# A change to a kernel

A Trainium2 kernel in raw Bass. Each change is traced through the code before it is run; then its result is given, and at the end why.

## The kernel

This version passes the check below. Parts that the changes do not touch are left out, as marked.

~~~python
from contextlib import ExitStack
import concourse.bass as bass
from concourse import mybir
F32 = mybir.dt.float32
BF16 = mybir.dt.bfloat16
ACT = mybir.ActivationFunctionType
ALU = mybir.AluOpType
AX = mybir.AxisListType
P = 128
NSEQ, S, D = 16, 512, 128
NT = S // P
EPS = 1e-5
MASKED = -1e30
E0 = 8
HID = 512
NC = HID // P
LAT = 64
BUCKETS = 32
BIASW = P + S
# ... lines 20 to 25 left out
NH, DH = 16, 8
# ... lines 27 to 32 left out
PARAMS1 = [
    ("wq", D), ("wqs", D), ("wk", D), ("wks", D), ("wv", D), ("wo", D),
    ("ga", E1 + E1 * RANK), ("gate_b", NT * E1), ("wi", HID), ("wi_b", NC), ("wof", HID),
# ... lines 36 to 42 stand in the diff
    for name, width in fields:
        out[name] = (at, width)
        at += width
    return out, at
def past(value):
    return not isinstance(value, int) or value > 0
class Seq:
    def __init__(self, quo, par, n):
        self.quo, self.par, self.n = quo, par, n
        self.i = quo * n + par
    def back(self, k):
        m = self.par - k
        return Seq(self.quo + m // self.n, m % self.n, self.n)
class Chain:
    def __init__(self, sem, steps, passed):
        self.sem, self.steps, self.passed = sem, steps, passed
    def begin(self, eng, s):
        self.eng, self.base, self.n = eng, s.i * self.steps, 0
    def step(self, ins):
        self.n += 1
        ins.then_inc(self.sem, 1)
        self.eng.wait_ge(self.sem, self.base + self.n)
        if not isinstance(self.base, int):
            self.eng.sem_inc(self.passed, 1)
    def last(self, ins):
        self.n += 1
        ins.then_inc(self.sem, 1)
    def end(self):
        assert self.n == self.steps, (self.n, self.steps)
def over_sequences(eng, turn, n, stages):
    last = NSEQ + stages - 1
# ... lines 74 to 84 left out
def layer0(nc, resid, x_d, prm0_d, cst0_d, cst, skew_d, for_layer1, passed):
    with ExitStack() as ctx:
        sem = lambda n: ctx.enter_context(nc.semaphore(n))
        sb = lambda n, shape, dt=F32: ctx.enter_context(nc.sbuf_tensor("l0_" + n, shape, dt))
# ... lines 89 to 91 left out
        prm = lambda n: prm_t[:, at0[n][0]:at0[n][0] + at0[n][1]]
        cst0 = lambda n: cst_t[:, atc[n][0]:atc[n][0] + atc[n][1]]
        identf = cst("ident")
        identb, selb = sb("identb0", [P, P], BF16), sb("selb", [64, HID], BF16)
        w1f, w2f = sb("w1f", [P, HID]), sb("w2f", [P, NC, D])
        bias, rows, tab = sb("bias", [P, S]), sb("bias_rows", [P, BIASW]), sb("table_cols", [BUCKETS, P])
        with ExitStack() as sctx:
# ... lines 99 to 102 left out
            ps = sctx.enter_context(nc.psum_tensor("fold_ps", [P, 4, 512], F32))
            block = sctx.enter_context(nc.Block())
            @block.sync
            def _(sp):
                sp.dma_start(cst_t[:, :], cst0_d).then_inc(params_in, 16)
                sp.wait_ge(scaled, 2)
                sp.dma_start(skew_d[:, :], rows[:, :]).then_inc(skew_out, 16)
# ... lines 110 to 120 left out
            def _(pool):
                pool.wait_ge(skew_in, 16)
                nc.gpsimd.affine_select(out=bias[:, :], in_=bias[:, :], compare_op=ALU.is_ge, fill=MASKED,
                                        base=0, pattern=[[1, S]], channel_multiplier=-1).then_inc(bias_ok, 1)
# ... lines 125 to 170 left out
        psum = lambda n: ctx.enter_context(nc.psum_tensor(n, [P, 512], F32))
        X, Y = psum("X"), psum("Y")
        G = [psum("G0"), psum("G1")]
        Z = [psum("Z0"), psum("Z1")]
        BC = [psum("BC0"), psum("BC1")]
        x_in = [sem("x_in0"), sem("x_in1")]
        const_ok, rstd_ok, xn_ok = sem("const_ok"), sem("rstd_ok"), sem("xn_ok")
# ... lines 178 to 182 left out
        y_ps, x1_ok, clamp_ok, sq_ok = sem("y_ps"), sem("x1_ok"), sem("clamp_ok"), sem("sq_ok")
# ... lines 184 to 316 left out
        def _(pe):
# ... lines 318 to 329 left out
            def scores(a, kb, bank, lo):
                w = S - kb * P
                pe.matmul(bank[:, lo:lo + w], kT[:, kb * P:(kb + 1) * P], qT[:, kb * P:S], start=True, stop=True
                          ).then_inc(sim_ps, 1)
# ... lines 334 to 359 left out
            def turn(pe, s, on):
# ... lines 361 to 416 left out
                for t in range(NT):
                    if on[2]:
                        output(b, t)
                    if t == 0 and on[0]:
                        pe.wait_ge(xn_ok, s.i + 1)
# ... lines 422 to 425 left out
                        mm.then_inc(xT_ps, 1)
            over_sequences(pe, turn, 2, 3)
        @block.vector
        def _(dve):
            dve.wait_ge(const_ok, 6)
            def gating(a, k):
# ... lines 432 to 439 left out
                if k == 1:
                    tt(pair_sums[:, :, 0:3], grp[:, :, 0:3], grp[:, :, 1:4], ALU.add)
                    tt(pair_sums[:, :, 3:5], grp[:, :, 0:2], grp[:, :, 2:4], ALU.add)
                    last = tt(pair_sums[:, :, 5:6], grp[:, :, 0:1], grp[:, :, 3:4], ALU.add)
                if k == 2:
                    last = red(top_s[:, :], pair_sums[:, :, :], AX.X, ALU.max)
                if k == 3:
                    ts = top_s[:, :].rearrange("p (t g) -> p t g", g=2)
                    tt(in_group[:, :, 0:1], ts[:, :, 0:1], ts[:, :, 1:2], ALU.is_ge)
                    last = tt(in_group[:, :, 1:2], ts[:, :, 0:1], ts[:, :, 1:2], ALU.is_lt)
                if k == 4:
                    last = tt(grp, grp, in_group[:, :, :].rearrange("p t g -> p (t g)").unsqueeze(2)
                              .to_broadcast([P, 2 * NT, E0 // 2]), ALU.mult)
                if k == 5:
# ... lines 454 to 456 left out
                    last = tt(ties[:, :, :, :], other, own, ALU.is_ge)
                flat = lambda m: m[:, :, :, :].rearrange("p t e f -> p (t e f)")
                if k == 6:
                    last = tt(flat(ties), flat(ties), cst0("before"), ALU.mult)
                if k == 7:
                    last = tt(flat(above), flat(above), flat(ties), ALU.max)
                if k == 8:
                    last = red(rank[:, :, :], above[:, :, :, :], AX.X, ALU.add)
                if k == 9:
                    last = nc.vector.scalar_tensor_tensor(out=picked[:, :, 0:E0], in0=rank[:, :, :], scalar=1.5,
                                                          in1=score, op0=ALU.is_lt, op1=ALU.mult)
                if k == 10:
                    last = red(gsum[:, :], picked[:, :, :], AX.X, ALU.add)
                if k == 11:
                    last = nc.vector.reciprocal(gsum[:, :], gsum[:, :])
                if k == 12:
# ... lines 473 to 476 left out
                    last = tt(parts(0), picked[:, :, 0:E0], inverse, ALU.mult)
                if k == 13:
                    tt(gate_r[:, :, :], gate_w[:, :, :], parts(0), ALU.subtract)
                    last = tt(parts(1), gate_w[:, :, :], parts(0), ALU.subtract)
                last.then_inc(gate_step, 1)
            def gating_end(a):
                dve.wait_ge(gate_step, GATING * (a.i + 1))
                nc.vector.tensor_tensor(w3[:, :, 2 * E0:3 * E0], gate_r[:, :, :], w3[:, :, E0:2 * E0], ALU.subtract
                                        ).then_inc(w3_ok, 1)
# ... lines 486 to 493 stand in the diff
                else:
                    dve.wait_ge(poly_ok, POLY * a.i + 3 * (i - 1) + u + 1)
                nc.vector.scalar_tensor_tensor(out=t, in0=fac[:, i, c:c + w], scalar=ERF_FACTORS[i][1],
                                               in1=(t if i else wsc[:, c:c + w]), op0=ALU.add, op1=ALU.mult
# ... lines 498 to 504 left out
            def biased(a, u):
                for kb, c, w in KB:
                    if UNITS[u][0] <= c < UNITS[u][0] + UNITS[u][1]:
                        dve.wait_ge(sim_ps, 4 * a.i + (1, 3, 4)[u])
                        last = nc.vector.scalar_tensor_tensor(
                            out=wsc[:, c:c + w], in0=Z[u % 2][:, c - UNITS[u][0]:c - UNITS[u][0] + w],
                            scalar=1.0 / (S * STD2), in1=bias[:, 0:w], op0=ALU.mult, op1=ALU.add)
                last.then_inc(z_ok, 1)
# ... lines 513 to 517 left out
            def normalise(s, x, tiles):
# ... lines 519 to 521 left out
                for t in tiles:
                    last = nc.vector.tensor_scalar(xn[:, s.par, t, :], x[:, t, :], mv[:, t, 0:1], rstd[:, t:t + 1],
                                                   ALU.subtract, ALU.mult)
                if t == NT - 1:
                    last.then_inc(xn_ok, 1)
            def turn(dve, s, on):
                a, b = s.back(1), s.back(2)
                if on[0]:
# ... lines 530 to 532 left out
                    for t in range(NT):
                        last = nc.vector.bn_stats(st6[:, t, :], x[:, t, :])
                    ln_chain.step(last)
                    if past(s.i):
                        dve.wait_ge(rstd_ok, s.i)
                        dve.sem_inc(passed, 1)
# ... lines 539 to 542 left out
                if on[1]:
# ... lines 544 to 546 left out
                    nc.vector.scalar_tensor_tensor(out=uq[:, :], in0=G[(9 * a.par) % 2][:, :], scalar=prm("bqk"),
                                                   in1=sigq[:, :], op0=ALU.add, op1=ALU.mult).then_inc(uq_ok, 1)
                if on[2]:
                    scaled(b, 0)
                if on[1]:
# ... lines 552 to 559 left out
                    nc.vector.tensor_tensor(vt[:, :], X[:, :], prm("bv"), ALU.add).then_inc(vt_ok, 1)
# ... lines 561 to 595 left out
                if on[0]:
# ... lines 597 to 599 left out
                    nc.vector.tensor_copy(xnT[:, s.par, :], X[:, :]).then_inc(xT_ok, 1)
# ... lines 601 to 604 left out
                if on[2]:
                    dve.wait_ge(y_ps, b.i + 1)
                    xb = resid[:, bass.ds(b.i * S, S)]
                    nc.vector.tensor_tensor(xb, xb, Y[:, :], ALU.add).then_inc(x1_ok, 1)
            over_sequences(dve, turn, 2, 3)
            dve.wait_ge(x1_ok, NSEQ)
def layer1(nc, resid, cst, prm, cst1, out_d, scratch, passed):
# ... lines 612 to 638 stand in the diff
        set_ok, dset_ok, rstd_ok, xn_ok = sem("set_ok"), sem("dset_ok"), sem("rstd_ok"), sem("xn_ok")
        xT_ps, xT_ok, q_ps, k_ps, rope_ok, v_ps, v_ok = (sem("xT_ps"), sem("xT_ok"), sem("q_ps"), sem("k_ps"),
                                                         sem("rope_ok"), sem("v_ps"), sem("v_ok"))
# ... lines 642 to 657 stand in the diff
                  [(0, 2, 0, 0), (0, 0, 0, 384), (1, 2, 1, 0), (1, 0, 1, 384)],
                  [(2, 2, 0, 0), (2, 0, 0, 384), (3, 2, 1, 0), (3, 0, 1, 384)],
                  [(h, 1, h % 2, 256 * (h // 2)) for h in range(4)]]
        TUNITS = [[(h, 0, 0, 0), (h, 1, 1, 0), (h, 3, 1, 384)] for h in range(4)]
        TUNITS.append([(h, 2, h % 2, 256 * (h // 2)) for h in range(4)])
        UN = len(TUNITS)
        ECOL = {(h, kb): unit * 1024 + bank * 512 + col
                for unit, blocks in enumerate(TUNITS) for h, kb, bank, col in blocks}
        LAG = 5
        def quad_of(j, t, u, on):
            return (t, j - 1, on[3]) if j else (u, 3, on[4])
        def value_quad_of(j, t, u, on):
            return [(u, 2, on[4]), (u, 3, on[4]), (t, 0, on[3]), (t, 1, on[3])][j]
# ... lines 671 to 676 stand in the diff
                    sp.wait_ge(x2_ok, v.i + 1)
                    sp.sem_inc(passed, 1)
                    sp.dma_start(out_d[bass.ds(v.i, 1), :, :].rearrange("s (t p) d -> p (s t) d", p=P),
                                 resid[:, bass.ds(v.i * S, S)].rearrange("p (t d) -> p t d", d=D)).then_inc(stored, 16)
                if on[3]:
                    sp.wait_ge(mT_ok, t.i + 1)
                    sp.sem_inc(passed, 1)
                    if past(32 * t.i):
                        sp.wait_ge(m_in, 32 * t.i)
                        sp.sem_inc(passed, 1)
                    sp.dma_start(m_d[t.par], mT[:, :]).then_inc(m_out, 16)
                    sp.wait_ge(m_out, 16 * (t.i + 1))
                    sp.sem_inc(passed, 1)
                    for half in range(2):
                        rows = m_d[t.par].rearrange("(m g f) n -> f m g n", m=3, f=2)[half]
                        sp.dma_start(Q[64 * half + ROWS:64 * half + ROWS + 3, t.par, :, :], rows).then_inc(m_in, 16)
                if on[4]:
# ... lines 694 to 700 stand in the diff
                    for side in range(2):
# ... lines 702 to 708 stand in the diff
                        sp.sem_inc(passed, 1)
                    for side, (stack, order) in enumerate(((Q, QPART), (K, KPART))):
                        for slot, part in enumerate(order):
                            for half in range(2):
                                lo = 64 * half + slot * DH
                                rows = qk_d[a.par, side, part].rearrange("(g f d) n -> f d g n", f=2, d=DH)[half]
                                sp.dma_start(stack[lo:lo + DH, a.par, :, :], rows).then_inc(stack_in, 16)
                if on[4]:
                    store_heads(sp, u, 3)
                    for r in range(2):
                        sp.wait_ge(o_out[r], 16 * 2 * (u.i + 1))
                        sp.sem_inc(passed, 1)
                    if past(u.i):
                        sp.wait_ge(normed_ok, u.i)
                        sp.sem_inc(passed, 1)
                    if past(u.i):
                        sp.wait_ge(rec_ok, u.i)
                        sp.sem_inc(passed, 1)
                    o = o_d[u.par].rearrange("(h r) n -> h r n", r=32)
                    sp.dma_start(heads[:, :], o[:, 0:DH, :]).then_inc(o_in, 16)
                    sp.dma_start(denom[:, :], o[:, DH, :].rearrange("h (b n) -> h b n", b=8)).then_inc(o_in, 16)
                    sp.wait_ge(rec_ok, u.i + 1)
                    sp.sem_inc(passed, 1)
# ... lines 732 to 738 stand in the diff
                    store_heads(sp, t, 1)
            def store_heads(sp, seq, q):
                sp.wait_ge(avs_ok, 4 * seq.i + q + 1)
                sp.sem_inc(passed, 1)
                sp.dma_start(o_d[seq.par, q * P:(q + 1) * P, :], avs[:, q % 2, :]).then_inc(o_out[q % 2], 16)
# ... lines 744 to 746 left out
        def _(pool):
            nc.gpsimd.memset(halfneg[:, :], -0.5).then_inc(set_ok, 1)
            nc.gpsimd.memset(low[:, :, :], 0.0).then_inc(set_ok, 1)
            nc.gpsimd.memset(V[:, :, :, :, :], 0.0).then_inc(set_ok, 1)
# ... lines 751 to 775 stand in the diff
                    pool_chain.begin(pool, s)
# ... lines 777 to 792 stand in the diff
            def turn(act, s, on):
                a, t, u = s.back(1), s.back(3), s.back(4)
                for k in range(4 * UN):
# ... lines 796 to 808 stand in the diff
                            act.wait_ge(hid_ps, NC * a.i)
                        nc.scalar.activation(xnT[:, :], X[:, :], ACT.Copy).then_inc(xT_ok, 1)
                    if k == 2 and on[3]:
                        act.wait_ge(mT_ps, t.i + 1)
                        if past(16 * t.i):
                            act.wait_ge(m_out, 16 * t.i)
                        nc.scalar.activation(mT[:, :], X[0:3 * NH, 0:S // 2].bitcast(BF16), ACT.Copy).then_inc(mT_ok, 1)
                    if k == 8 and on[1]:
                        act.wait_ge(low_ps, a.i + 1)
                        nc.scalar.activation(lowT[:, :], X[:, :], ACT.Copy).then_inc(lowT_ok, 1)
# ... lines 819 to 825 left out
                    if n == 4:
                        seq, q, live = value_quad_of(j, t, u, on)
                        if live:
                            act.wait_ge(av_ps, 4 * seq.i + q + 1)
                            if past(16 * (2 * seq.i + q // 2)):
                                act.wait_ge(o_out[q % 2], 16 * (2 * seq.i + q // 2))
                            nc.scalar.activation(avs[:, q % 2, :], AVB[:, :], ACT.Copy).then_inc(avs_ok, 1)
            over_sequences(act, turn, 3, LAG)
# ... lines 834 to 868 stand in the diff
                w = S - kb * P
                for h in range(4):
                    c = ECOL[(h, kb)]
                    mm = pe.matmul(AVB[32 * h:32 * h + 32, kb * P:S], V[:, t.par, kb, 4 * q + h, :], E[:, buf, c:c + w],
                                   start=(kb == 0), stop=(kb == NT - 1))
                if kb == NT - 1:
                    mm.then_inc(av_ps, 1)
            def general(k, a, t, u, on):
                if k == 0 and on[1]:
                    pe.wait_ge(xn_ok, a.i + 1)
                    if past(a.i):
                        pe.wait_ge(ffn_ok, a.i)
                    for i in range(NT):
                        mm = pe.transpose(X[:, i * P:(i + 1) * P], xn[:, i, :], identf)
                    mm.then_inc(xT_ps, 1)
                if k in (1, 3) and on[1]:
# ... lines 885 to 893 left out
                    for g in range(2):
                        mm = pe.matmul(G[g][:, :], prm(names[g]), xnT[:, :], start=True, stop=True)
                    mm.then_inc(q_ps if k == 1 else k_ps, 1)
                if k == 2 and on[3]:
                    pe.wait_ge(max_chain.sem, max_chain.steps * (t.i + 1))
                    pe.sem_inc(passed, 1)
                    if on[1]:
                        pe.wait_ge(xT_ok, a.i + 1)
                        pe.sem_inc(passed, 1)
                    pe.wait_ge(ffn_ok, 1)
                    pe.sem_inc(passed, 1)
                    for i in range(NT):
                        mm = pe.transpose(X[0:3 * NH, 0:S // 2].bitcast(BF16)[:, i * P:(i + 1) * P], mparts[:, i, :],
                                          identb[:, :])
                    mm.then_inc(mT_ps, 1)
                if k == 5 and on[1]:
                    if on[3]:
                        pe.wait_ge(mT_ok, t.i + 1)
                    for i in range(NT):
                        mm = pe.matmul(X[:, i * 40:(i + 1) * 40], xnT[:, i * P:(i + 1) * P], prm("ga"),
                                       start=True, stop=True)
                    mm.then_inc(ga_ps, 1)
                if k == 8 and on[1]:
                    pe.wait_ge(top_chain.sem, top_chain.steps * (a.i + 1))
                    for i in range(NT):
                        mm = pe.transpose(X[:, i * P:(i + 1) * P], low[:, i, :], identf)
                    mm.then_inc(low_ps, 1)
                if k == 9 and on[1]:
                    pe.wait_ge(lowT_ok, a.i + 1)
                    for i in range(NT):
                        mm = pe.matmul(X[:, i * P:(i + 1) * P], xnT[:, i * P:(i + 1) * P], prm("wv"),
                                       start=True, stop=True)
                    mm.then_inc(v_ps, 1)
# ... lines 927 to 939 left out
                if 14 <= k < 14 + NT and on[1]:
# ... lines 941 to 944 left out
                    for c in range(NC):
                        mm = pe.matmul(X[:, i * P:(i + 1) * P], hid[:, c, i * P:(i + 1) * P],
                                       prm("wof")[:, c * D:(c + 1) * D], start=(c == 0), stop=(c == NC - 1))
                    if i == NT - 1:
                        mm.then_inc(ffn_ps, 1)
                if k == 18 and on[4]:
                    pe.wait_ge(normed_ok, u.i + 1)
                    if on[1]:
                        pe.wait_ge(hid_ok, NC * (a.i + 1))
                    for i in range(NT):
                        mm = pe.matmul(G[0][:, i * P:(i + 1) * P], normed[:, i * P:(i + 1) * P], prm("wo"),
                                       start=True, stop=True)
                    mm.then_inc(wo_ps, 1)
            def turn(pe, s, on):
# ... lines 959 to 970 stand in the diff
                            values(seq, q, n, (j + 1) % 2)
# ... lines 972 to 1016 stand in the diff
                ch, tt = top_chain, nc.vector.tensor_tensor
                te = lambda k: gl[:, k, :].rearrange("p (t e) -> p t e", e=E1)
                per_t = gl[:, 3, 0:NT].unsqueeze(2).to_broadcast([P, NT, E1])
                ga = X[:, 0:NT * 40].rearrange("p (t c) -> p t c", c=40)
                ch.begin(dve, a)
                dve.wait_ge(ga_ps, a.i + 1)
                ch.step(tt(te(0), ga[:, :, 0:E1], prm("gate_b").rearrange("p (t e) -> p t e", e=E1), ALU.add))
                ch.step(nc.vector.tensor_reduce(gl[:, 3, 0:NT], te(0), AX.X, ALU.max))
                ch.step(tt(te(1), te(0), per_t, ALU.is_equal))
# ... lines 1026 to 1030 left out
                ch.last(tt(low[:, :, 0:E1 * RANK].rearrange("p t (e r) -> p t e r", r=RANK),
                           ga[:, :, E1:40].rearrange("p t (e r) -> p t e r", r=RANK),
                           te(2).unsqueeze(3).to_broadcast([P, NT, E1, RANK]), ALU.mult))
                ch.end()
            def turn(dve, s, on):
                a, m, u = s.back(1), s.back(2), s.back(4)
                if on[0]:
# ... lines 1038 to 1047 stand in the diff
                        ln_chain.step(last)
                        if past(s.i):
                            dve.wait_ge(rstd_ok, s.i)
                            dve.sem_inc(passed, 1)
                        for t in range(NT):
                            last = nc.vector.bn_aggr(mv[:, t, :], st6[:, t, :])
                        ln_chain.last(last)
                        ln_chain.end()
                    if k == 9 and on[1]:
                        dve.wait_ge(v_ps, a.i + 1)
                        if past(4 * (a.i - 2)):
                            dve.wait_ge(av_ps, 4 * (a.i - 2))
                        nc.vector.tensor_copy(V[:, a.par, :, :, 0:DH],
# ... lines 1061 to 1072 stand in the diff
                        for t in range(NT):
                            last = nc.vector.tensor_scalar(xn[:, t, :], x[:, t, :], mv[:, t, 0:1], rstd[:, t:t + 1],
                                                           ALU.subtract, ALU.mult)
                        last.then_inc(xn_ok, 1)
                    if k == 18 and on[1]:
                        xa = resid[:, bass.ds(a.i * S, S)]
                        dve.wait_ge(ffn_ps, a.i + 1)
                        dve.wait_ge(biased_ok, a.i + 1)
                        nc.vector.tensor_tensor(xa, xa, X[:, :], ALU.add).then_inc(ffn_ok, 1)
                    if k == 19 and on[4]:
                        xu = resid[:, bass.ds(u.i * S, S)]
# ... lines 1084 to 1091 stand in the diff
        self.tile, self.dram = tile, dram
        self.at, _ = offsets(fields)
    def __call__(self, name):
        a, w = self.at[name]
        return self.tile[:, a:a + w]
def program(nc, x_d, prm0_d, cst0_d, cst_d, prm1_d, cst1_d, out_d):
# ... lines 1098 to 1104 stand in the diff
            return Fields(ctx.enter_context(nc.sbuf_tensor(name, [P, w], F32)), dram, table)
        resid = ctx.enter_context(nc.sbuf_tensor("resid", [P, NSEQ * S], F32))
        cst = fields("consts_sb", cst_d, CONSTS)
        prm1, cst1 = fields("params1_sb", prm1_d, PARAMS1), fields("consts1_sb", cst1_d, CONSTS1)
        layer0(nc, resid, x_d, prm0_d, cst0_d, cst, skew_d, (prm1, cst1), passed)
        layer1(nc, resid, cst, prm1, cst1, out_d, scratch, passed)
def pack(np, fields, values, rows=P):
    at, width = offsets(fields)
    out = np.zeros((rows, width), np.float32)
# ... lines 1114 to 1143 left out
        "wo_b": tiled(v["L1_ffn_wo_b"], NT), "lora_b": B,
    })
def constants(np):
# ... lines 1147 to 1151 left out
    r, h = np.arange(3 * E0)[:, None], np.arange(HID)[None, :]
    sel = (h // LAT == r % E0).astype(np.float32)
    e = np.arange(E0)
    before = np.broadcast_to(np.tile((e[None, :] < e[:, None]).reshape(-1), NT), (P, NT * E0 * E0))
    c0 = pack(np, CONSTS0, {"hot": hot, "sel": sel, "ones": np.ones((P, P), np.float32), "before": before})
    c = pack(np, CONSTS, {"ident": np.eye(P, dtype=np.float32),
                          "order": np.broadcast_to(np.tile(np.arange(E0, 0, -1), NT), (P, NT * E0))})
    freq = (1.0 / np.float32(10000.0) ** (np.arange(0, DH, 2, dtype=np.float32) / DH)).astype(np.float32)
    angle = np.tile(np.repeat(freq, 2), NH)[:, None] * np.arange(S, dtype=np.float32)[None, :]
# ... lines 1161 to 1168 stand in the diff
    import concourse.bacc as bacc
    from concourse.bass_utils import run_bass_kernel_spmd
    v = {n: np.asarray(a) for n, a in inputs.items()}
    c0, c, c1 = constants(np)
    arrays = {"x": np.ascontiguousarray(v["L0_attn_x"]), "params0": layout0(np, v), "consts0": c0, "consts": c,
              "params1": layout1(np, v), "consts1": c1}
    nc = bacc.Bacc("TRN2", target_bir_lowering=False, num_devices=1)
    args = [nc.dram_tensor(n, a.shape, F32, kind="ExternalInput").ap() for n, a in arrays.items()]
# ... lines 1177 to 1180 left out
~~~

## The check

Each version is built for the chip and then run in the instruction-level simulator with its race detector on. The run must end, and the outputs must be finite and agree with the reference within bounds. A version can fail by a data race, a semaphore race, a deadlock, NaN or inf, wrong values, a read of memory that it has not written, or a refusal by the build. The simulator fills memory that was never written with NaN and refuses most reads of bytes that still belong to an earlier tile.

## Change 1, to the kernel above

~~~diff
--- before.py
+++ after.py
@@ -36,7 +36,7 @@
     ("wo_b", S), ("lora_b", HID),
 ]
 CONSTS0 = [("hot", BIASW), ("sel", HID), ("ones", P), ("before", NT * E0 * E0)]
-CONSTS1 = [("cos", S), ("sin", S), ("mask_qk", P), ("mask_kq", P)]
+CONSTS1 = [("cos", S), ("sin", S), ("mask_qk", P)]
 CONSTS = [("ident", P), ("order", NT * E0)]
 def offsets(fields):
     at, out = 0, {}
@@ -486,8 +486,7 @@
             def polynomial(a, i, u):
                 c, w = UNITS[u]
                 t = att[:, a.par, c:c + w]
-                if past(6 * a.i + 4 + i):
-                    dve.wait_ge(sq_ok, 6 * a.i + 4 + i)
+                dve.wait_ge(sq_ok, 6 * a.i + 4 + i)
                 if i == 0:
                     if past(a.i - 1):
                         dve.wait_ge(y_ps, a.i - 1)
@@ -612,27 +611,28 @@
     QPART, KPART = (0, 0, 0, 1, 1, 2), (0, 1, 2, 0, 1, 0)
     ROWS = 6 * DH
     SCALE = DH ** -0.5
-    qk_d, m_d, o_d, r_d = scratch
+    qk_d, m_d, o_d, r_d, ones_d = scratch
     with ExitStack() as ctx:
         sem = lambda n: ctx.enter_context(nc.semaphore("b_" + n))
         sb = lambda n, shape, dt=F32: ctx.enter_context(nc.sbuf_tensor("l1_" + n, shape, dt))
         identf = cst("ident")
         identb = sb("identb", [P, P], BF16)
-        mask_qk, mask_kq = sb("mask_qk", [P, P], BF16), sb("mask_kq", [P, P], BF16)
+        mask_qk, ones_row = sb("mask_qk", [P, P], BF16), sb("ones_row", [1, S], BF16)
         Q, K = sb("Q", [P, 3, NH // 2, S], BF16), sb("K", [P, 3, NH // 2, S], BF16)
         V = sb("V", [P, 3, NT, NH, 32])
         E = sb("E", [P, 2, 5120])
         xn, xnT = sb("xn", [P, NT, D]), sb("xnT", [P, S])
         rope = sb("rope", [P, 2, 2, S])
-        parts = sb("parts", [P, 2, 3, S], BF16)
+        parts, rest = sb("parts", [P, 2, 3, S], BF16), sb("rest", [P, 2, S])
         hid = sb("hid", [P, NC, S])
         low, lowT = sb("low", [P, NT, P]), sb("lowT", [P, S])
         gl = sb("gl", [P, 4, NT * E1])
         st6, mv, rstd, halfneg = sb("st6", [P, NT, 6]), sb("mv", [P, NT, 2]), sb("rstd", [P, NT]), sb("halfneg", [P, NT])
-        negmax, mparts, mT = sb("negmax", [P, NT, NH]), sb("mparts", [P, NT, 3 * NH], BF16), sb("mT", [3 * NH, S], BF16)
+        negmax, maxrest = sb("negmax", [P, 3, NT, NH]), sb("maxrest", [P, NT, NH])
+        mparts, mT = sb("mparts", [P, NT, 3 * NH], BF16), sb("mT", [3 * NH, S], BF16)
         avs = sb("avs", [P, 2, S])
-        heads, denom, recip, spread, normed = (sb("heads", [P, S]), sb("denom", [P, S // 8]), sb("recip", [P, S // 8]),
-                                               sb("spread", [P, S]), sb("normed", [P, S]))
+        heads, denom, recip, normed = (sb("heads", [P, S]), sb("denom", [P, S // 8]), sb("recip", [P, S // 8]),
+                                       sb("normed", [P, S]))
         psum = lambda n, shape: ctx.enter_context(nc.psum_tensor("l1_" + n, shape, F32))
         MB, TB = psum("MB", [P, 2, 512]), psum("TB", [P, 2, 512])
         AVB, X, G = psum("AVB", [P, 512]), psum("X", [P, 512]), [psum("G0", [P, 512]), psum("G1", [P, 512])]
@@ -642,16 +642,18 @@
         ga_ps, low_ps, lowT_ok, hid_ps, hid_ok, ffn_ps, ffn_ok = (sem("ga_ps"), sem("low_ps"), sem("lowT_ok"), sem("hid_ps"),
                                                                   sem("hid_ok"), sem("ffn_ps"), sem("ffn_ok"))
         biased_ok = sem("biased_ok")
-        m_ps, max_ok, mT_ps, mT_ok, m_out, m_in = (sem("m_ps"), sem("max_ok"), sem("mT_ps"), sem("mT_ok"), sem("m_out"),
-                                                   sem("m_in"))
-        t_ps, exp_ok, av_ps, avs_ok = sem("t_ps"), sem("exp_ok"), sem("av_ps"), sem("avs_ok")
+        mT_ps, mT_ok, m_out, m_in = sem("mT_ps"), sem("mT_ok"), sem("m_out"), sem("m_in")
+        m_ps, max_ok = [sem("m_ps0"), sem("m_ps1")], [sem("max_ok0"), sem("max_ok1")]
+        t_ps, exp_ok = [sem("t_ps0"), sem("t_ps1")], [sem("exp_ok0"), sem("exp_ok1")]
+        av_ps, avs_ok = sem("av_ps"), sem("avs_ok")
         parts_out, stack_in = [sem("q_parts_out"), sem("k_parts_out")], sem("stack_in")
         o_out, o_in, rec_ok, r_out, r_in, normed_ok, wo_ps, x2_ok, stored = (
             [sem("even_o_out"), sem("odd_o_out")], sem("o_in"), sem("rec_ok"), sem("r_out"), sem("r_in"), sem("normed_ok"), sem("wo_ps"),
             sem("x2_ok"), sem("stored"))
         ln_chain, pool_chain = Chain(sem("ln_chain"), 2, passed), Chain(sem("pool_chain"), 1, passed)
-        part_chain, top_chain = Chain(sem("part_chain"), 10, passed), Chain(sem("top_chain"), 7, passed)
-        max_chain = Chain(sem("max_chain"), 4, passed)
+        part_chain, top_chain = Chain(sem("part_chain"), 6, passed), Chain(sem("top_chain"), 7, passed)
+        max_chain = Chain(sem("max_chain"), 3, passed)
+        masked_ok, ones_out, ones_in = sem("masked_ok"), sem("ones_out"), sem("ones_in")
         def head(h):
             return slice(64 * (h % 2), 64 * (h % 2) + ROWS), slice(64 * (h % 2), 64 * (h % 2) + ROWS + 3), h // 2
         MUNITS = [[(0, 3, 0, 0), (1, 3, 1, 0)], [(2, 3, 0, 0), (3, 3, 1, 0)],
@@ -671,6 +673,14 @@
         block = ctx.enter_context(nc.Block())
         @block.sync
         def _(sp):
+            sp.wait_ge(dset_ok, 3)
+            sp.dma_start(ones_d, ones_row[:, :]).then_inc(ones_out, 16)
+            sp.wait_ge(ones_out, 16)
+            for half in range(2):
+                lo = 64 * half + ROWS
+                sp.dma_start(K[lo:lo + 3, :, :, :].rearrange("p b g n -> p (b g) n"),
+                             bass.AP(tensor=ones_d.tensor, offset=0, ap=[[0, 3], [0, 3 * NH // 2], [1, S]])
+                             ).then_inc(ones_in, 16)
             def turn(sp, s, on):
                 a, t, u, v = s.back(1), s.back(3), s.back(4), s.back(5)
                 if on[5]:
@@ -694,7 +704,7 @@
                     store_heads(sp, u, 2)
                 if on[1]:
                     for side in range(2):
-                        sp.wait_ge(part_chain.sem, part_chain.steps * a.i + 5 * (side + 1))
+                        sp.wait_ge(part_chain.sem, part_chain.steps * a.i + 3 * (side + 1))
                         sp.sem_inc(passed, 1)
                         sp.dma_start(qk_d[a.par, side].rearrange("m p n -> p m n"), parts[:, side, :, :]
                                      ).then_inc(parts_out[side], 16)
@@ -702,7 +712,7 @@
                         sp.wait_ge(parts_out[side], 16 * (a.i + 1))
                         sp.sem_inc(passed, 1)
                     if past(UN * 4 * (a.i - 2)):
-                        sp.wait_ge(t_ps, UN * 4 * (a.i - 2))
+                        sp.wait_ge(t_ps[1], UN * 4 * (a.i - 2))
                         sp.sem_inc(passed, 1)
                     if past(16 * 24 * a.i):
                         sp.wait_ge(stack_in, 16 * 24 * a.i)
@@ -732,7 +742,10 @@
                     sp.dma_start(r_d[u.par].rearrange("h (b n) -> (h b) n", b=8), recip[:, :]).then_inc(r_out, 16)
                     sp.wait_ge(r_out, 16 * (u.i + 1))
                     sp.sem_inc(passed, 1)
-                    sp.dma_start(spread[:, :], bass.AP(tensor=r_d.tensor, offset=u.par * NH * S,
+                    if past(u.i):
+                        sp.wait_ge(wo_ps, u.i)
+                        sp.sem_inc(passed, 1)
+                    sp.dma_start(normed[:, :], bass.AP(tensor=r_d.tensor, offset=u.par * NH * S,
                                                        ap=[[S, NH], [0, DH], [1, S]])).then_inc(r_in, 16)
                 if on[3]:
                     store_heads(sp, t, 0)
@@ -751,25 +764,63 @@
             pool.wait_ge(set_ok, 3)
             nc.gpsimd.memset(V[:, :, :, :, DH:DH + 1], 1.0).then_inc(set_ok, 1)
             pool.wait_ge(set_ok, 4)
-            def split(pool, a, side):
-                x, part = rope[:, side, 0, :], lambda k: parts[:, side, k, :]
+            def split(a, side):
+                r0, r1, part = rope[:, side, 0, :], rope[:, side, 1, :], lambda k: parts[:, side, k, :]
                 pool.wait_ge(rope_ok, 2 * a.i + side + 1)
                 pool.sem_inc(passed, 1)
                 if past(16 * a.i):
                     pool.wait_ge(parts_out[side], 16 * a.i)
-                ch = part_chain
-                ch.step(nc.gpsimd.tensor_tensor(x, x, rope[:, side, 1, :], ALU.add))
-                ch.step(nc.gpsimd.tensor_scalar(part(0), x, 1.0, None, ALU.mult))
-                ch.step(nc.gpsimd.tensor_tensor(x, x, part(0), ALU.subtract))
-                ch.step(nc.gpsimd.tensor_scalar(part(1), x, 1.0, None, ALU.mult))
-                ch.last(nc.gpsimd.tensor_tensor(part(2), x, part(1), ALU.subtract))
+                ch, tt = part_chain, nc.gpsimd.tensor_tensor
+                tt(part(0), r0, r1, ALU.add)
+                ch.step(tt(rest[:, 0, :], r0, r1, ALU.add))
+                tt(part(1), rest[:, 0, :], part(0), ALU.subtract)
+                ch.step(tt(rest[:, 1, :], rest[:, 0, :], part(0), ALU.subtract))
+                ch.last(tt(part(2), rest[:, 1, :], part(1), ALU.subtract))
+            def split_max(t):
+                ch, nm, tt = max_chain, negmax[:, t.par, :, :], nc.gpsimd.tensor_tensor
+                ch.begin(pool, t)
+                pool.wait_ge(max_ok[1], UN * 4 * (t.i + 1))
+                pool.sem_inc(passed, 1)
+                if past(t.i):
+                    pool.wait_ge(mT_ps, t.i)
+                    pool.sem_inc(passed, 1)
+                ch.step(nc.gpsimd.tensor_scalar(mparts[:, :, 0:NH], nm, 1.0, None, ALU.mult))
+                tt(mparts[:, :, NH:2 * NH], nm, mparts[:, :, 0:NH], ALU.subtract)
+                ch.step(tt(maxrest[:, :, :], nm, mparts[:, :, 0:NH], ALU.subtract))
+                ch.last(tt(mparts[:, :, 2 * NH:3 * NH], maxrest[:, :, :], mparts[:, :, NH:2 * NH], ALU.subtract))
+                ch.end()
+            def causal(j, t, u, on):
+                seq, q, live = quad_of(j, t, u, on)
+                if live:
+                    for kb in range(NT):
+                        if kb != 1:
+                            pool.wait_ge(exp_ok[0], UN * (4 * seq.i + q) + (5 if kb == 2 else 4))
+                            pool.sem_inc(passed, 1)
+                        if kb != 0:
+                            pool.wait_ge(exp_ok[1], UN * (4 * seq.i + q) + (5 if kb == 2 else 4))
+                            pool.sem_inc(passed, 1)
+                        lo, step = ECOL[(0, kb)], ECOL[(1, kb)] - ECOL[(0, kb)]
+                        if kb == 2:
+                            step = 256
+                        blocks = E[:, j % 2, lo:lo + 3 * step + P]
+                        blocks = bass.AP(tensor=blocks.tensor, offset=blocks.offset, ap=[list(blocks.ap[0]), [step, 4], [1, P]])
+                        nc.gpsimd.affine_select(out=blocks, in_=blocks, compare_op=ALU.is_ge, fill=0.0, base=0,
+                                                pattern=[[0, 4], [1, P]], channel_multiplier=-1).then_inc(masked_ok, 1)
             def turn(pool, s, on):
-                a, u = s.back(1), s.back(4)
+                a, t, u = s.back(1), s.back(3), s.back(4)
+                if on[3]:
+                    split_max(t)
                 if on[1]:
                     part_chain.begin(pool, a)
-                    split(pool, a, 0)
-                    split(pool, a, 1)
+                    split(a, 0)
+                causal(0, t, u, on)
+                if on[1]:
+                    split(a, 1)
                     part_chain.end()
+                    x = resid[:, bass.ds(a.i * S, S)]
+                    pool.wait_ge(xn_ok, a.i + 1)
+                    nc.gpsimd.tensor_tensor(x, x, prm("wo_b"), ALU.add).then_inc(biased_ok, 1)
+                causal(1, t, u, on)
                 if on[0]:
                     pool.wait_ge(ln_chain.sem, 2 * (s.i + 1))
                     pool.sem_inc(passed, 1)
@@ -777,16 +828,12 @@
                     pool_chain.step(nc.gpsimd.tensor_scalar(rstd[:, :], mv[:, :, 1], EPS, None, ALU.add))
                     nc.gpsimd.tensor_tensor(rstd[:, :], rstd[:, :], halfneg[:, :], ALU.pow).then_inc(rstd_ok, 1)
                     pool_chain.end()
+                causal(2, t, u, on)
                 if on[4]:
                     pool.wait_ge(o_in, 32 * (u.i + 1))
                     pool.wait_ge(r_in, 16 * (u.i + 1))
-                    if past(u.i):
-                        pool.wait_ge(wo_ps, u.i)
-                    nc.gpsimd.tensor_tensor(normed[:, :], heads[:, :], spread[:, :], ALU.mult).then_inc(normed_ok, 1)
-                if on[1]:
-                    x = resid[:, bass.ds(a.i * S, S)]
-                    pool.wait_ge(xn_ok, a.i + 1)
-                    nc.gpsimd.tensor_tensor(x, x, prm("wo_b"), ALU.add).then_inc(biased_ok, 1)
+                    nc.gpsimd.tensor_tensor(normed[:, :], heads[:, :], normed[:, :], ALU.mult).then_inc(normed_ok, 1)
+                causal(3, t, u, on)
             over_sequences(pool, turn, 3, LAG)
         @block.scalar
         def _(act):
@@ -796,13 +843,14 @@
                     j, n = divmod(k, UN)
                     seq, q, live = quad_of(j, t, u, on)
                     if live:
-                        act.wait_ge(t_ps, UN * (4 * seq.i + q) + n + 1)
-                        if n == 0:
-                            if past(4 * seq.i + q - 1):
-                                act.wait_ge(av_ps, 4 * seq.i + q - 1)
-                        nc.scalar.activation(E[:, j % 2, 1024 * n:1024 * (n + 1)],
-                                             TB[:, :, :].rearrange("p b n -> p (b n)"), ACT.Exp, scale=SCALE
-                                             ).then_inc(exp_ok, 1)
+                        for bank in range(2):
+                            act.wait_ge(t_ps[bank], UN * (4 * seq.i + q) + n + 1)
+                            if n == 0 and bank == 0:
+                                if past(4 * seq.i + q - 1):
+                                    act.wait_ge(av_ps, 4 * seq.i + q - 1)
+                            lo = 1024 * n + 512 * bank
+                            nc.scalar.activation(E[:, j % 2, lo:lo + 512], TB[:, bank, :], ACT.Exp, scale=SCALE
+                                                 ).then_inc(exp_ok[bank], 1)
                     if k == 0 and on[1]:
                         act.wait_ge(xT_ps, a.i + 1)
                         if past(NC * a.i):
@@ -834,35 +882,36 @@
         @block.tensor
         def _(pe):
             pe.wait_ge(set_ok, 4)
-            pe.wait_ge(dset_ok, 5)
-            def maxima(m, j, n):
-                if j == 0 and n == 0:
+            pe.wait_ge(dset_ok, 3)
+            pe.wait_ge(ones_in, 32)
+            def maxima(m, j, n, bank):
+                if j == 0 and n == 0 and bank == 0:
                     pe.wait_ge(stack_in, 16 * 24 * (m.i + 1))
                 if past(UN * (4 * m.i + j) + n):
-                    pe.wait_ge(max_ok, UN * (4 * m.i + j) + n)
-                for h, qt, bank, lo in MUNITS[n]:
-                    rows, _, g = head(4 * j + h)
-                    w = (qt + 1) * P
-                    pe.matmul(MB[:, bank, lo:lo + w], Q[rows, m.par, g, qt * P:w], K[rows, m.par, g, 0:w],
-                              start=True, stop=False)
-                    mm = pe.matmul(MB[:, bank, lo + qt * P:lo + w], identb[:, :], mask_qk[:, :], start=False, stop=True)
-                mm.then_inc(m_ps, 1)
-            def scores(t, q, n):
-                if n == 0:
+                    pe.wait_ge(max_ok[bank], UN * (4 * m.i + j) + n)
+                for h, qt, b, lo in MUNITS[n]:
+                    if b == bank:
+                        rows, _, g = head(4 * j + h)
+                        w = (qt + 1) * P
+                        pe.matmul(MB[:, bank, lo:lo + w], Q[rows, m.par, g, qt * P:w], K[rows, m.par, g, 0:w],
+                                  start=True, stop=False)
+                        mm = pe.matmul(MB[:, bank, lo + qt * P:lo + w], identb[:, :], mask_qk[:, :], start=False, stop=True)
+                mm.then_inc(m_ps[bank], 1)
+            def scores(t, q, n, bank):
+                if n == 0 and bank == 0:
                     pe.wait_ge(m_in, 32 * (t.i + 1))
                 if past(UN * (4 * t.i + q) + n):
-                    pe.wait_ge(exp_ok, UN * (4 * t.i + q) + n)
-                for h, kb, bank, lo in TUNITS[n]:
-                    _, rows, g = head(4 * q + h)
-                    w = S - kb * P
-                    pe.matmul(TB[:, bank, lo:lo + w], K[rows, t.par, g, kb * P:(kb + 1) * P], Q[rows, t.par, g, kb * P:S],
-                              start=True, stop=False)
-                    mm = pe.matmul(TB[:, bank, lo:lo + P], identb[:, :], mask_kq[:, :], start=False, stop=True)
-                mm.then_inc(t_ps, 1)
+                    pe.wait_ge(exp_ok[bank], UN * (4 * t.i + q) + n)
+                for h, kb, b, lo in TUNITS[n]:
+                    if b == bank:
+                        _, rows, g = head(4 * q + h)
+                        w = S - kb * P
+                        mm = pe.matmul(TB[:, bank, lo:lo + w], K[rows, t.par, g, kb * P:(kb + 1) * P],
+                                       Q[rows, t.par, g, kb * P:S], start=True, stop=True)
+                mm.then_inc(t_ps[bank], 1)
             def values(t, q, kb, buf):
+                pe.wait_ge(masked_ok, NT * (4 * t.i + q) + kb + 1)
                 if kb == 0:
-                    if past(UN * (4 * t.i + q + 1)):
-                        pe.wait_ge(exp_ok, UN * (4 * t.i + q + 1))
                     if past(4 * t.i + q):
                         pe.wait_ge(avs_ok, 4 * t.i + q)
                     pe.wait_ge(v_ok, t.i + 1)
@@ -959,12 +1008,16 @@
                 a, m, t, u = s.back(1), s.back(2), s.back(3), s.back(4)
                 for k in range(4 * UN):
                     j, n = divmod(k, UN)
+                    seq, q, live = quad_of(j, t, u, on)
                     if on[2]:
-                        maxima(m, j, n)
-                    seq, q, live = quad_of(j, t, u, on)
+                        maxima(m, j, n, 0)
                     if live:
-                        scores(seq, q, n)
+                        scores(seq, q, n, 0)
                     general(k, a, t, u, on)
+                    if on[2]:
+                        maxima(m, j, n, 1)
+                    if live:
+                        scores(seq, q, n, 1)
                     if n < NT:
                         seq, q, live = value_quad_of(j, t, u, on)
                         if live:
@@ -972,45 +1025,30 @@
             over_sequences(pe, turn, 3, LAG)
         @block.vector
         def _(dve):
-            for i, (dst, src) in enumerate(((identb, identf), (mask_qk, cst1("mask_qk")), (mask_kq, cst1("mask_kq")))):
-                nc.vector.tensor_copy(dst[:, :], src).then_inc(dset_ok, 1)
-            for half in range(2):
-                nc.vector.memset(K[64 * half + 32:64 * half + 64, :, :, :], 1.0).then_inc(dset_ok, 1)
+            nc.vector.memset(ones_row[:, :], 1.0).then_inc(dset_ok, 1)
+            nc.vector.tensor_copy(identb[:, :], identf).then_inc(dset_ok, 1)
+            nc.vector.tensor_copy(mask_qk[:, :], cst1("mask_qk")).then_inc(dset_ok, 1)
             dve.wait_ge(set_ok, 4)
-            def rowmax(m, j, n):
-                dve.wait_ge(m_ps, UN * (4 * m.i + j) + n + 1)
+            def rowmax(m, j, n, bank):
+                dve.wait_ge(m_ps[bank], UN * (4 * m.i + j) + n + 1)
                 if j == 0 and n == 0:
-                    if past(max_chain.steps * m.i):
-                        dve.wait_ge(max_chain.sem, max_chain.steps * m.i)
+                    if past(max_chain.steps * (m.i - 2)):
+                        dve.wait_ge(max_chain.sem, max_chain.steps * (m.i - 2))
                 red = nc.vector.tensor_reduce
-                h = 4 * j + 2 * (n % 2)
+                h = 4 * j + 2 * (n % 2) + bank
                 if n < 2:
-                    last = red(negmax[:, 3, h:h + 2], MB[:, :, :], AX.X, ALU.max, negate=True)
+                    last = red(negmax[:, m.par, 3, h:h + 1], MB[:, bank, :], AX.X, ALU.max, negate=True)
                 elif n < 4:
-                    red(negmax[:, 2, h:h + 2], MB[:, :, 0:384], AX.X, ALU.max, negate=True)
-                    last = red(negmax[:, 0, h:h + 2], MB[:, :, 384:512], AX.X, ALU.max, negate=True)
+                    red(negmax[:, m.par, 2, h:h + 1], MB[:, bank, 0:384], AX.X, ALU.max, negate=True)
+                    last = red(negmax[:, m.par, 0, h:h + 1], MB[:, bank, 384:512], AX.X, ALU.max, negate=True)
                 else:
-                    last = red(negmax[:, 1, 4 * j:4 * j + 4].rearrange("p (h b) -> p b h", b=2),
-                               MB[:, :, :].rearrange("p b (h n) -> p b h n", n=256), AX.X, ALU.max, negate=True)
-                last.then_inc(max_ok, 1)
-            def split_max(m):
-                ch = max_chain
-                ch.begin(dve, m)
-                dve.wait_ge(max_ok, UN * 4 * (m.i + 1))
-                dve.sem_inc(passed, 1)
-                if past(m.i):
-                    dve.wait_ge(mT_ps, m.i)
-                    dve.sem_inc(passed, 1)
-                ch.step(nc.vector.tensor_copy(mparts[:, :, 0:NH], negmax[:, :, :]))
-                ch.step(nc.vector.tensor_tensor(negmax[:, :, :], negmax[:, :, :], mparts[:, :, 0:NH], ALU.subtract))
-                ch.step(nc.vector.tensor_copy(mparts[:, :, NH:2 * NH], negmax[:, :, :]))
-                ch.last(nc.vector.tensor_tensor(mparts[:, :, 2 * NH:3 * NH], negmax[:, :, :], mparts[:, :, NH:2 * NH],
-                                                ALU.subtract))
-                ch.end()
+                    last = red(negmax[:, m.par, 1, 4 * j:4 * j + 4].rearrange("p (h b) -> p b h", b=2)[:, bank, :],
+                               MB[:, bank, :].rearrange("p (h n) -> p h n", n=256), AX.X, ALU.max, negate=True)
+                last.then_inc(max_ok[bank], 1)
             def rotate(a, side):
                 dve.wait_ge(k_ps if side else q_ps, a.i + 1)
-                if past(part_chain.steps * (a.i - 1) + 5 * (side + 1)):
-                    dve.wait_ge(part_chain.sem, part_chain.steps * (a.i - 1) + 5 * (side + 1))
+                if past(part_chain.steps * (a.i - 1) + 3 * (side + 1)):
+                    dve.wait_ge(part_chain.sem, part_chain.steps * (a.i - 1) + 3 * (side + 1))
                 nc.vector.tensor_tensor(rope[:, side, 0, :], G[0][:, :], cst1("cos"), ALU.mult)
                 nc.vector.tensor_tensor(rope[:, side, 1, :], G[1][:, :], cst1("sin"), ALU.mult).then_inc(rope_ok, 1)
             def top1(a):
@@ -1038,10 +1076,11 @@
                     x = resid[:, bass.ds(s.i * S, S)].rearrange("p (t d) -> p t d", d=D)
                 for k in range(4 * UN):
                     if on[2]:
-                        rowmax(m, *divmod(k, UN))
+                        rowmax(m, *divmod(k, UN), 0)
+                        rowmax(m, *divmod(k, UN), 1)
                     if k in (1, 3) and on[1]:
                         rotate(a, k // 2)
-                    if k == 4 and on[0]:
+                    if k == 7 and on[0]:
                         ln_chain.begin(dve, s)
                         for t in range(NT):
                             last = nc.vector.bn_stats(st6[:, t, :], x[:, t, :])
@@ -1061,12 +1100,12 @@
                                               X[:, :].rearrange("p (t h d) -> p t h d", t=NT, d=DH)).then_inc(v_ok, 1)
                     if k == 5 and on[1]:
                         top1(a)
-                    if k == 11 and on[4]:
+                    if k == 13 and on[4]:
                         dve.wait_ge(o_in, 32 * (u.i + 1))
                         if past(16 * u.i):
                             dve.wait_ge(r_out, 16 * u.i)
                         nc.vector.reciprocal(recip[:, :], denom[:, :]).then_inc(rec_ok, 1)
-                    if k == 13 and on[0]:
+                    if k == 14 and on[0]:
                         dve.wait_ge(rstd_ok, s.i + 1)
                         if past(s.i):
                             dve.wait_ge(xT_ps, s.i)
@@ -1084,8 +1123,6 @@
                         dve.wait_ge(wo_ps, u.i + 1)
                         dve.wait_ge(ffn_ok, u.i + 1)
                         nc.vector.tensor_tensor(xu, xu, G[0][:, :], ALU.add).then_inc(x2_ok, 1)
-                if on[2]:
-                    split_max(m)
             over_sequences(dve, turn, 3, LAG)
 class Fields:
     def __init__(self, tile, dram, fields):
@@ -1098,7 +1135,8 @@
     passed = nc.alloc_semaphore("waits_passed")
     skew_d = nc.dram_tensor("bias_skew", (P, BIASW), F32)
     scratch = (nc.dram_tensor("qk_parts", (3, 2, 3, P, S), BF16).ap(), nc.dram_tensor("max_rows", (3, 3 * NH, S), BF16).ap(),
-               nc.dram_tensor("head_rows", (3, NH * 32, S), F32).ap(), nc.dram_tensor("recip_rows", (3, NH, S), F32).ap())
+               nc.dram_tensor("head_rows", (3, NH * 32, S), F32).ap(), nc.dram_tensor("recip_rows", (3, NH, S), F32).ap(),
+               nc.dram_tensor("ones_row", (1, S), BF16).ap())
     with ExitStack() as ctx:
         def fields(name, dram, table):
             _, w = offsets(table)
@@ -1161,8 +1199,7 @@
     sign = np.tile(np.array([-1.0, 1.0], np.float32), D // 2)[:, None]
     i = np.arange(P)
     c1 = pack(np, CONSTS1, {"cos": np.cos(angle), "sin": np.sin(angle) * sign,
-                            "mask_qk": np.where(i[None, :] > i[:, None], MASKED, 0.0),
-                            "mask_kq": np.where(i[None, :] < i[:, None], MASKED, 0.0)})
+                            "mask_qk": np.where(i[None, :] > i[:, None], MASKED, 0.0)})
     return c0, c, c1
 def kernel(**inputs):
     import numpy as np
~~~

### Trace

1. Hunks in order.
- `CONSTS1`: drops `mask_kq`.
- `polynomial`: its `sq_ok` wait becomes unconditional.
- Layer 1 tiles: adds `ones_row`, `rest`, `maxrest` and `ones_d`; `negmax` gets 3 slots; `spread` goes.
- Semaphores: `m_ps`, `max_ok`, `t_ps`, `exp_ok` become per-bank pairs; chains become 6 and 3 steps; `masked_ok`, `ones_out`, `ones_in` are new.
- SP: ones rows go to `K` by DMA; waits use 3*(side+1) and `t_ps[1]`; a `wo_ps` wait precedes the DMA into `normed`.
- Pool: new `split`, `split_max`, `causal`; the turn is reordered; `normed` is multiplied in place.
- ACT: exp per bank.
- PE: `maxima` and `scores` per bank, with `general` between the banks; `values` waits on `masked_ok`.
- DVE: `rowmax` per bank; LN moves to k=7, reciprocal to 13, xn to 14.

2. `polynomial`. The wait value `6 * a.i + 4 + i` is at least 4 at i=0, so `past` was true for every integer. Same wait.

3. Space. Per partition: resid 32768, prm1 2892*4=11568, cst 640, cst1 4608 give 49584. Q and K take 49152, V 24576, E 40960: 164272. xn/xnT 4096, rope 8192, parts 6144, rest 4096, hid 8192, low/lowT 4096: 199088. gl 512 (with E1=8, RANK=4, from the 40 columns), statistics 160, identb/mask_qk 512, ones_row 1024: 201296. negmax 768, maxrest 256, mparts 384, mT 1024: 203728. avs 4096, heads/denom/recip/normed 4608: 212432. The Trainium skill gives about 208 KiB (about 212,800 bytes) usable. It fits by about 400 bytes, so small unlisted constants are a residual risk. PSUM stays at eight banks.

4. Ones rows. The old memset covered K rows 32..63 of each half. `head` reads rows 0..47 for maxima and 0..50 for scores; stack slots write lo = 64*half+0..47. The DMA fills 48..50 over [3,24,512]; the source steps 0,0,1 match. `sp.wait_ge(dset_ok, 3)` needs all three DVE increments, the memset among them. `ones_out` 16 orders the DRAM read, and `pe.wait_ge(ones_in, 32)` is the full sum of both DMAs. Rows 51..63 stay unwritten and nobody reads them.

5. Causal masking. The select keeps -p+n >= 0, query >= key, the complement of the dropped mask. Columns: kb=0 starts at 0, kb=1 at 512, kb=3 at 896, all step 1024. kb=2 heads start at 4096, 4608, 4352, 4864; step 256 from 4096 names the same four. The end is 4992 < 5120. Does it touch columns before exp wrote them? kb=0 waits bank 0 at base+4, kb=1 bank 1 at base+4, kb=2 both at base+5, kb=3 both at base+4. Unit 4 alone holds kb=2. Every block is covered. Unmasked entries are exponentiated first, but they become 0; the printed lines give no magnitude suggesting overflow.

6. E buffers. Quad (t,0) is written at j=1 into buffer 1, masked in `j % 2` = 1 and read at j=2 with (j+1)%2 = 1. Quad (t,2) uses buffer 1 at j=3 and is read next turn at j=0 from buffer 1. ACT overwrites quad number N's buffer after `av_ps` reaches N-1, meaning N-2 was consumed; PE had waited `masked_ok` for it, so Pool's writes are ordered too. `masked_ok` for seq 1, q 2, kb 3 is 4*6+4 = 28, matching seven quads of four.

7. Bank pairs. Every MUNITS and TUNITS unit has a block in each bank, so `mm` is defined. Bank 1 of TUNITS 0..3 is 384+128 columns; unit 4 has two blocks of 256: ACT's 512 columns are always written. PE refills bank b only after `exp_ok[b]` or `max_ok[b]` equals the unit number. In `rowmax` the head is 4j+2(n%2)+bank; at n=4 the rearranged slice gives heads 4j+bank and 4j+2+bank, the two blocks of that bank.

8. `split_max` waits only `max_ok[1]` at 20*(t.i+1). Are bank 0 maxima finished? The Trainium skill makes VectorE's queue strict FIFO, and a held-back next operation starts after the previous pipe empties; bank 0 is issued before bank 1, and several units' worth of it are long past. `m_ps[1]` also follows PE's in-order bank 0 matmuls. Slot reuse: `rowmax` waits 3*(m.i-2), the chain end for m.i-3. mparts reuse waits `mT_ps`.

9. Splits on Pool. The skill warns that consecutive Pool instructions are not a barrier across cores; all operands here share partitions, each core reading its own, and `ch.step` waits before each dependent read. Side 1 overwrites `rest[:,1]` only after its first step waited for value base+4, which includes side 0's last. Counts: 2*3 = 6, and step, step, last = 3. SP's 6*a.i+3 and +6 agree, as does `rotate`.

10. `normed`. PE's read of sequence u-1 ends at `wo_ps` u.i, which SP awaits before its DMA; Pool awaits `r_in` 16*(u.i+1) before the in-place product. Then `normed_ok` releases k=18. The old `wo_ps` wait on Pool is carried by this path.

11. Deadlock. Pool turn: split_max(t), split 0, causal 0, split 1, bias, causal 1, rstd, causal 2, normed, causal 3. split_max needs only last turn's maxima, and PE k=2 waits for it. causal(0) needs k=0..4, split 0 needs rope at k=1. values (u,3) at k=5..8 need causal(0). avs at ACT k=9 feeds SP, then DVE reciprocal at k=13; Pool rstd needs exp through k=9 and LN at k=7, before DVE k=14. Normed needs exp through k=14 and the reciprocal; PE waits at k=18. causal(3) needs k=15..19, consumed next turn.

12. PE now runs `general(k)` before bank 1 of k, so it must not need ACT or DVE general work of the same k. k=2 needs ACT k=0; k=5 needs ACT k=2; k=8 needs DVE k=5; k=9 needs ACT k=8; k=18 needs work from k=13. No cycle. The hid waits at k=10..17 are left out, so those remain undecided.

13. SP's stack reload waits `t_ps[1]` 20*(a.i-2), the last bank of the final unit of a.i-3; PE order covers bank 0. Moved bias: it needs the prior turn's `xn_ok`, and DVE k=18 still awaits `biased_ok`.

14. Weighing: no fault was met. The riskiest new access is Pool's in-place select on E beside ACT and PE, closed by `pe.wait_ge(masked_ok, NT * (4 * t.i + q) + kb + 1)` and the `exp_ok` waits. Residual risks are the margin of about 400 bytes and the unprinted hid waits. The forecast is a pass.

Verdict before the run: it passes the check (chance of passing: 79 in 100).

### Result

The version produced NaN or inf.

~~~text
NonfiniteError: dt.float32@l1_TB_set:[[1024, 128], [1, 512]]_acted has 2 nonfinite elements, 0.0030517578125%
~~~

## Trying a fix

The message names a result of an activation over one `TB` bank: `[[1024, 128], [1, 512]]` is 128 x 512 = 65536 elements, and 2 of them are 0.0030517578125%. `negmax` comes from `maxima`, which still adds `mask_qk`, so it bounds only keys at or before the query. The change dropped the `mask_kq` matmul from `scores`, so a later key in the diagonal block can exceed that bound until `ACT.Exp` overflows. `causal` writes its zeros only after `exp_ok`. A repair must bound those scores before `Exp`. Lifting the maximum over them could underflow the real terms. Restoring the constant and tile costs 512 + 256 bytes against the trace's margin of about 400. `mask_qk` as stationary operand and `identb` as moving operand give the transpose, which is the dropped mask.

~~~diff
--- before.py
+++ after.py
@@ -907,6 +907,7 @@
                         _, rows, g = head(4 * q + h)
                         w = S - kb * P
-                        mm = pe.matmul(TB[:, bank, lo:lo + w], K[rows, t.par, g, kb * P:(kb + 1) * P],
-                                       Q[rows, t.par, g, kb * P:S], start=True, stop=True)
+                        pe.matmul(TB[:, bank, lo:lo + w], K[rows, t.par, g, kb * P:(kb + 1) * P],
+                                  Q[rows, t.par, g, kb * P:S], start=True, stop=False)
+                        mm = pe.matmul(TB[:, bank, lo:lo + P], mask_qk[:, :], identb[:, :], start=False, stop=True)
                 mm.then_inc(t_ps[bank], 1)
             def values(t, q, kb, buf):
~~~

Every diagonal block receives `MASKED` where the key follows the query, so `Exp` gives 0 there and other entries stay bounded by the causal maximum. Both operands are covered by `pe.wait_ge(dset_ok, 3)`, no tile is added, and `mm` remains the last matmul of its bank, so the counts hold. The Pool select stays and agrees with the mask. A pass is likely; the risk is a later fault hidden by this stop, in the reordered turns or left-out waits. Chance of passing: 82 in 100.

The patched version passed the check.

The pass confirms that bounding the diagonal scores before `ACT.Exp` removes the non-finite values; the patched version was not run on a chip. The patch cures the fault. It gives up one part of the change: PE again adds a mask matmul per diagonal block, so the select in `causal` now zeroes entries that are already 0. The `masked_ok` wait in `values` still also orders PE's reads of `E` after `exp_ok`, since the change removed the direct wait there. `maxima` kept its mask and needs no mending.

## Why change 1 failed

The check decides the case: the result of an activation must be finite, even where a later instruction overwrites it. With `SCALE = DH ** -0.5` and DH = 8, about 0.354, fp32 exp passes its range when a score exceeds the subtracted maximum by about 251. Before the change, the `mask_kq` matmul with `start=False` added -1e30 to those entries ahead of exp.

On a chip, not run, harm is unlikely: the select overwrites exactly those blocks with 0 and `masked_ok` holds PE until then. This rests on the code's select with a fill.

The trace in hindsight. Step 5 met the place and let it go: "Unmasked entries are exponentiated first, but they become 0; the printed lines give no magnitude suggesting overflow." It treated missing evidence of large values as evidence of a bound, and judged only the final contents of `E`, although the check also fails inf on the way. The lines to compare were `maxima` and `scores`: one still adds its mask, the other became one matmul with `stop=True`. The input sizes are not printed, so certainty was not available, but this was the riskiest place.

Step 14 repeats the slip by ranking the `E` ordering first. The space sum in step 3, the columns in step 5 and the counts in step 9 hold on recount. The patched version leaves that space sum as it was, because it builds the mask from `mask_qk` and `identb`.

To carry over. When a mask moves from before an exp to after it, check which entries the subtracted maximum covers: that maximum gives no upper bound for entries outside the set, and an inf that is later overwritten still fails a check on intermediate values.
